# A change to a kernel

A Trainium2 kernel in raw Bass. Each change is traced through the code before it is run; then its result is given, and at the end why.

## The inputs

From the reference program:

~~~python
kernel_name = 'mk_gnn_resnorm_d2_gnn_r32_424d79'
~~~

The reference program's inputs, by name, type and shape:

~~~text
x: float32 [3125, 128]
src: int32 [100000]
dst: int32 [100000]
edge_type_9: int32 [100000]
L0_gnn_W_msg: float32 [128, 128]
L0_gnn_b_msg: float32 [128]
L0_gnn_edge_embed: float32 [9, 128]
L0_gnn_W_ih: float32 [384, 128]
L0_gnn_W_hh: float32 [384, 128]
L0_gnn_b_ih: float32 [384]
L0_gnn_b_hh: float32 [384]
L1_gnn_w_self1: float32 [128, 256]
L1_gnn_w_neigh1: float32 [128, 256]
L1_gnn_b1: float32 [256]
L1_gnn_w_self2: float32 [256, 128]
L1_gnn_w_neigh2: float32 [256, 128]
L1_gnn_b2: float32 [128]
~~~

## The kernel

This version passes the check below. Parts that the changes do not touch are left out, as marked.

~~~python
import concourse.bass as bass
from concourse import mybir
from contextlib import ExitStack
N, E, F, H2, NTYPE = 3125, 100000, 128, 256, 9
P = 128
TILES = -(-N // P)
LAST = N - (TILES - 1) * P
LASTW = 64
DW = (TILES - 1) * P + LASTW
CHUNKS = -(-E // P)
FULL = E // P
TAIL = E - FULL * P
U = 6
V = U // 2
SHARES = ((0, 1, 2), (3, 4, 5), (6, 7))
LEAST = len(SHARES)
BATCHES = -(-CHUNKS // U)
assert BATCHES + LEAST < 1 << 10 and LEAST * TILES < BATCHES
LAG = 3
DIVIDE = -(-(1 << 16) // U)
assert all(n * DIVIDE >> 16 == n // U for n in range(CHUNKS + U)) and (CHUNKS + U) * DIVIDE < 1 << 24
CP = CHUNKS + LEAST * U
assert (BATCHES + LEAST - 1) * U <= CP
DIGITS, GROUPS, BITS = 8, 3, 3
MAIN = GROUPS * P
assert DIGITS * BITS <= 24 and DIGITS * GROUPS == TILES - 1
SPAN = MAIN + (LAST + -LAST % 4)
TURNED = MAIN + P
WIDE = SPAN + NTYPE
ROW = WIDE + -WIDE % 4
RING = 4
PLANES = TURNED + (RING - 1) * MAIN
PAD_DST = 4000
CENTER = N // 2
NC = TILES // 4
PARTS = 3
CUTS = (0, 9, 18, TILES)
EARLY = 4
EARLY_BANKS = (2, 3, 5, 6)
EARLY_CUTS = (0, 7, 13, 19, TILES)
SCRATCH = 2048
def graph_kernel(nc, x, xT, dst_c, dst_t, src_c, src_t, typ_c, typ_t, wmsgT, bmsg, embed, wihT, whhT,
                 bgate, wself1, wneigh1, b1, wself2, wneigh2, b2, x1_dram, y_dram, res_dram, out):
    fp32, bf16, fp16 = mybir.dt.float32, mybir.dt.bfloat16, mybir.dt.float16
    i32, u32 = mybir.dt.int32, mybir.dt.uint32
    ALU, ACT, AX = mybir.AluOpType, mybir.ActivationFunctionType, mybir.AxisListType
    SIZE = {fp32: 4, i32: 4, u32: 4, bf16: 2, fp16: 2}
    ds = bass.ds
    ctx = ExitStack()
    top = [nc.sbuf_base + (-nc.sbuf_base) % 32]
    def nbytes(shape, dt):
        n = SIZE[dt]
        for s in shape[1:]:
            n *= s
        return n + (-n) % 32
    def place(region, name, shape, dt):
        t = nc.alloc_sbuf_tensor_at(name, shape, dt, offset=region[0])
        region[0] += nbytes(shape, dt)
        return t
    def region(size):
        at = top[0]
        top[0] += size + (-size) % 32
        return at
    def sb(name, shape, dt):
        return place(top, name, shape, dt)
    part_bytes = TILES * PARTS * F * 2
    AT_at = region(TILES * DW * 2)
    AT = place([AT_at], "AT", [P, TILES, DW], bf16)
    A_at, B_at, W_at = region(part_bytes), region(part_bytes), region(CP * NTYPE * 2 + TURNED * 4 + 64)
    D_again = AT[:, TILES - 1 - U:TILES - 1, (TILES - 2) * P:(TILES - 1) * P]
    r = [A_at]
    digits = place(r, "digits", [P, PLANES], i32)
    packedT = place(r, "packedT", [P, TURNED], i32)
    S = place(r, "S", [P, U, ROW], bf16)
    D = place(r, "D", [P, U, P], bf16)
    dst2 = place(r, "dst2", [P, CP, 2], fp16)
    assert r[0] <= A_at + part_bytes
    sums_at = A_at + part_bytes - 5 * 2048
    assert all(sums_at + 2048 * (q - 1) >= A_at + 4 * PARTS * F * 2 * q for q in range(1, 6))
    sums = [place([sums_at + 2048 * n], f"sums_{n + 1}", [P, 512], fp32) for n in range(5)]
    late_x = {n: place([at], f"x_{n}", [P, 512], fp32) for n, at in ((1, sums_at - 2048), (3, sums_at + 2048), (5, B_at))}
    r = [AT_at]
    raw_dst, raw_src, raw_typ = (place(r, n, [P, CP], i32) for n in ("raw_dst", "raw_src", "raw_typ"))
    last_i = place(r, "last_i", [TILES, CHUNKS], i32)
    src_high = place(r, "src_high", [P, CP], i32)
    src_low = place(r, "src_low", [P, CP], i32)
    src_digit = place(r, "src_digit", [P, CP], i32)
    typ_h = place(r, "typ_h", [P, CP], fp16)
    passed = place(r, "passed", [TILES, CHUNKS], bf16)
    bmsg_b, emb_s = (place(r, n, [NTYPE, F], fp32) for n in ("bmsg_b", "emb_s"))
# ... lines 91 to 94 left out
    T = place(r, "T", [P, NTYPE, CP], bf16)
    packed = place(r, "packed", [P, TURNED], fp32)
    x1p = place([A_at], "x1p", [P, TILES, PARTS, F], bf16)
    xp = place([B_at], "xp", [P, TILES, PARTS, F], bf16)
    slot = [place([W_at + 2048 * k], f"slot{k}", [P, 512], fp32) for k in range(8)]
    assert W_at + 8 * 2048 <= top[0]
    iota_at = top[0]
    iota_h = sb("iota_h", [P, SPAN], fp16)
    sums.append(place([iota_at], "sums_6", [P, LASTW], fp32))
    tile_off = sb("tile_off", [P, TILES + 1], fp32)
    iota_t = sb("iota_t", [P, 2, P], fp16)
    zero = sb("zero", [P, P], bf16)
    Cn = sb("Cn", [P, 4 * (NC + 1), NTYPE], fp32)
    c_stage = sb("c_stage", [P, 4, NTYPE], fp32)
    count = sb("count", [P, TILES, DIGITS], fp32)
    ident = sb("ident", [P, P], fp32)
    ones = sb("ones", [P, P], fp32)
    thr = sb("thr", [TILES, 1], fp32)
    tcol = sb("tcol", [TILES, 1], fp32)
    at_i = sb("at_i", [1, 32], i32)
    spans = sb("spans", [1, 32], fp32)
    plain = sb("plain", [1, 32], fp32)
    words = sb("words", [1, 32], fp32)
    extra = sb("extra", [1, 32], fp32)
    narrow = sb("narrow", [1, 8], fp32)
    entries = sb("entries", [1, 32], i32)
    verdict = sb("verdict", [P, 1], fp32)
    flag = sb("flag", [1, 4], fp32)
    flag_i = sb("flag_i", [1, 4], i32)
    ideg = sb("ideg", [P, TILES], fp32)
    Z_at = region(15 * F * 4)
# ... lines 126 to 161 left out
    with ctx:
        PS = ctx.enter_context(nc.psum_tensor("PS", [P, 8, 512], fp32))
        sems = {}
        def sem(name):
            if name not in sems:
                sems[name] = ctx.enter_context(nc.semaphore(name))
            return sems[name]
# ... lines 169 to 177 left out
        def tile_entry(eng, t):
            entry = eng.value_load(entries[0:1, ds(t, 1)], min_val=0, max_val=(1 << 20) - 1)
            first = (entry & 1023).with_bounds(min_val=0, max_val=BATCHES)
            more = (entry >> 10).with_bounds(min_val=2, max_val=BATCHES)
            return first, more
        def settle(eng, name):
            eng.sem_inc(sem(name), 1)
        def by_twos(q, start, end):
            return q.with_bounds(min_val=start, max_val=end - 2 + (end - start) % 2)
        def first_chunk(b):
            return (b * U).with_bounds(min_val=0, max_val=CP - U)
        def items_until(t, b, h):
            return b * U + t * (U - 1) + V * (h + 1)
        def is_general(eng):
            return eng.value_load(flag_i[0:1, 0:1], min_val=0, max_val=1)
        def general_rows(dve, v, general):
            def call(n):
                with dve.If(general):
                    if n == 0:
                        dve.wait_ge(sem("g_edges_in"), 96)
                        v.tensor_copy(g_dst[:, :], g_dst_i[:, :])
                        v.tensor_scalar(g_typ[:, :], g_typ_i[:, :], 0.0, float(NTYPE - 1), ALU.max, ALU.min).then_inc(sem("g_start"), 1)
                    else:
                        dve.wait_ge(sem("g_copied"), n)
                        v.memset(flag[:, 2:3], 0.0).then_inc(sem("g_start"), 1)
                    dve.wait_ge(sem("g_start"), n + 1)
                    with dve.Fori(0, CHUNKS) as c:
                        dve.wait_ge(sem("g_used"), c + n * CHUNKS)
                        v.tensor_scalar(g_onehot[:, :], g_iota[:, :], g_dst[:, ds(c, 1)], None, ALU.is_equal).then_inc(sem("g_onehot_set"), 1)
                        if n == 0:
                            v.tensor_scalar(g_rows[:, 0:NTYPE], g_iota[:, 0:NTYPE], g_typ[:, ds(c, 1)], None, ALU.is_equal).then_inc(sem("g_types_set"), 1)
                        else:
                            v.tensor_copy(g_idx[:, :], g_src[:, ds(c, 1)]).then_inc(sem("g_idx_set"), 1)
                with dve.Else():
                    dve.nop()
            return call
        def plane(f):
            at = f % RING
            return (TURNED + (at - 1) * MAIN if at else 0, MAIN if f else TURNED)
        def is_dense(t):
            return isinstance(t, int) and t < LAG
        def s_at(q):
            return sums[q - 1] if q else slot[0]
        def x_at(q):
            return late_x[q] if q % 2 else slot[2]
        def sizes(q):
            return (512, P, 4) if q < NC else (LASTW, LASTW, 1)
        block = ctx.enter_context(nc.Block())
        def is_general_after_flag(eng):
            eng.wait_ge(sem("flag_set"), 1)
            return is_general(eng)
        @block.sync
        def _(sp):
# ... lines 231 to 243 left out
            for to, of in matrices:
                sp.dma_start(to, of).then_inc(sem("matrices_in"), 16)
            general = is_general_after_flag(sp)
            with sp.If(general):
                sp.wait_ge(sem("g_pads_set"), 1)
                for ti, m, t in ((g_dst_i, dst_c, dst_t), (g_src, src_c, src_t), (g_typ_i, typ_c, typ_t)):
                    sp.dma_start(ti[:, 0:FULL], m).then_inc(sem("g_edges_in"), 16)
                    sp.dma_start(ti[0:TAIL, FULL:FULL + 1], t).then_inc(sem("g_edges_in"), 16)
            with sp.Else():
                sp.nop()
            def x_load(q):
                if q == 1:
                    sp.wait_ge(sem("digits_stored"), (TILES + 1) * DIGITS)
                elif q == 3:
                    sp.wait_ge(sem("p1_m_sum"), 3)
                elif q == 5:
                    sp.wait_ge(sem("late_out"), 2)
                elif q:
                    sp.wait_ge(sem("p1_y"), q - 1)
                cols = min(512, N - q * 512)
                sp.dma_start(x_at(q)[:, 0:cols], xT[:, q * 512:q * 512 + cols]).then_inc(sem(f"p1_xT_in{q % 2}"), 16)
            def x1_store(q):
                sp.wait_ge(sem("p1_x1"), q + 1)
                if q < NC:
                    sp.dma_start(x1_dram[q * 512:q * 512 + 512, :].rearrange("(t p) f -> p t f", p=P),
                                 slot[6][:, :].rearrange("p (t f) -> p t f", f=F)).then_inc(sem("p1_x1_out"), 16)
                else:
                    sp.dma_start(x1_dram[q * 512:q * 512 + LASTW, :], slot[6][0:LASTW, 0:F]).then_inc(sem("p1_x1_out"), 16)
# ... lines 272 to 278 left out
            def rows_dma(dram, sl, q, last, store, name):
                if last:
                    at, tile_rows = dram[ds(q * 512, LASTW), :], sl[0:LASTW, 0:F]
                else:
                    at = dram[ds(q * 512, 512), :].rearrange("(t p) f -> p t f", p=P)
                    tile_rows = sl[:, :].rearrange("p (t f) -> p t f", f=F)
                to, of = (at, tile_rows) if store else (tile_rows, at)
                sp.dma_start(to, of).then_inc(sem(name), 16)
            def pass2_store(q, last):
                sp.wait_ge(sem("p2_yf"), q + 1)
                rows_dma(y_dram, slot[4], q, last, True, "p2_y_out")
                sp.wait_ge(sem("p2_res"), q + 1)
                rows_dma(res_dram, slot[5], q, last, True, "p2_res_out")
# ... lines 292 to 303 left out
            def rows_in(q, par, last=False):
                if not isinstance(q, int) or q >= 2:
                    sp.wait_ge(sem("p3_sum"), 3 * (q - 1))
                rows_dma(res_dram, slot[par], q, last, False, f"p3_in{par}")
                rows_dma(x1_dram, slot[2 + par], q, last, False, f"p3_in{par}")
            def rows_out(q, par):
                sp.wait_ge(sem("p3_out"), q + 1)
                rows_dma(out, slot[6 + par], q, False, True, f"p3_stored{par}")
# ... lines 312 to 328 left out
        def _(pool):
# ... lines 330 to 345 left out
            def tile_iota(t, par):
                g.tensor_tensor(iota_t[:, par, :], iota_h[:, 0:P], tile_off[:, ds(t, 1)].to_broadcast([P, P]), ALU.add).then_inc(sem("iota_t_set"), 1)
            g.memset(packed[:, SPAN:], 0.0)
            g.memset(xp[:, TILES - 1, :, :], 0.0).then_inc(sem("xp_zeroed"), 1)
# ... lines 350 to 352 left out
            def type_columns(c0, half):
                where = half * V
                g.tensor_copy(S[:, where:where + V, SPAN:WIDE],
                              T[:, :, ds(c0 + where, V)].rearrange("p k c -> p c k")).then_inc(sem("types_placed"), 1)
            for half in range(2):
                type_columns(0, half)
# ... lines 359 to 385 left out
            def gather(call, table_dram):
                with pool.If(general):
                    with pool.Fori(0, CHUNKS) as c:
                        pool.wait_ge(sem("g_idx_set"), c + (call - 1) * CHUNKS + 1)
                        settle(pool, "pool_settled")
                        g.indirect_dma_start(g_rows[:, :], None, table_dram,
                                             bass.IndirectOffsetOnAxis(ap=g_idx[:, 0:1].bitcast(u32), axis=0)).then_inc(sem("g_rows_in"), 16)
                with pool.Else():
                    pool.nop()
            def low_parts(name, target, q, last):
                rows, k = (LASTW, 1) if last else (P, 4)
                full = slot[6 if name == "p1" else 4][0:rows, 0:k * F].rearrange("p (t f) -> p t f", f=F)
                rest = slot[0 if name == "p1" else 7][0:rows, 0:k * F].rearrange("p (t f) -> p t f", f=F)
                hi, mid, low = (target[0:rows, ds(4 * q, k), n, :] for n in range(PARTS))
                pool.wait_ge(sem(f"{name}_hi"), q + 1)
                g.tensor_tensor(rest, full, hi, ALU.subtract).then_inc(sem(f"{name}_rest"), 1)
                pool.wait_ge(sem(f"{name}_mid"), q + 1)
                g.tensor_tensor(low, rest, mid, ALU.subtract).then_inc(sem(f"{name}_low"), 1)
# ... lines 404 to 425 left out
        def _(dve):
            v = nc.vector
            chain = [0]
            def then(ins):
                chain[0] += 1
                ins.then_inc(sem("dve_chain"), 1)
                dve.wait_ge(sem("dve_chain"), chain[0])
            dve.wait_ge(sem("ends_in"), 16)
            dve.wait_ge(sem("consts"), 1)
            v.tensor_scalar(passed[:, 0:FULL], last_i[:, 0:FULL], thr[:, 0:1], None, ALU.is_lt, ALU.add,
                            accum_out=tcol[:, 0:1]).then_inc(sem("tile_columns"), 1)
            dve.wait_ge(sem("table_rows"), 1)
            then(v.tensor_scalar(at_i[:, 0:TILES], PS[0:1, 6, 0:TILES], float(CHUNKS - 1), float(DIVIDE), ALU.min, ALU.mult))
            then(v.tensor_scalar(at_i[:, 0:TILES], at_i[:, 0:TILES], 16, None, ALU.logical_shift_right))
            then(v.tensor_scalar(at_i[:, TILES:TILES + 1], at_i[:, TILES - 1:TILES], 2.0, float(BATCHES - 1), ALU.add, ALU.max))
            then(v.tensor_tensor(spans[:, 0:TILES], at_i[:, 1:TILES + 1], at_i[:, 0:TILES], ALU.subtract))
            v.tensor_reduce(narrow[:, 0:1], spans[:, 0:TILES], AX.X, ALU.min)
            then(v.scalar_tensor_tensor(out=words[:, 0:TILES], in0=spans[:, 0:TILES], scalar=1024.0, in1=at_i[:, 0:TILES], op0=ALU.mult, op1=ALU.add))
            v.tensor_tensor(extra[:, 0:TILES], words[:, 0:TILES], plain[:, 0:TILES], ALU.subtract)
# ... lines 445 to 448 left out
            dve.wait_ge(sem("src_in"), 32)
            v.tensor_scalar(src_high[:, :], raw_src[:, :], 10, 7, ALU.logical_shift_right, ALU.logical_shift_left)
            v.tensor_scalar(src_low[:, :], raw_src[:, :], P - 1, None, ALU.bitwise_and)
            then(v.tensor_scalar(src_digit[:, :], raw_src[:, :], 7, DIGITS - 1, ALU.logical_shift_right, ALU.bitwise_and))
            v.tensor_tensor(src_col[:, :], src_high[:, :], src_low[:, :], ALU.add)
            v.tensor_scalar(src_w[:, :].bitcast(i32), src_digit[:, :], float(BITS << 23), float(127 << 23), ALU.mult, ALU.add).then_inc(sem("keys_set"), 1)
            dve.wait_ge(sem("typ_in"), 32)
            then(v.tensor_scalar(typ_h[:, :], raw_typ[:, :], 0.0, float(NTYPE - 1), ALU.max, ALU.min))
            for k in range(NTYPE):
                ins = v.tensor_scalar(T[:, k, :], typ_h[:, :], float(k), None, ALU.is_equal)
            ins.then_inc(sem("edges_set"), 1)
            dve.wait_ge(sem("edges_set"), 1)
            def bias_sums():
                dve.wait_ge(sem("weights_in"), 16 * len(weights))
                v.tensor_tensor(rz_b[:, :], gate_b[:, 0:2], gate_b[:, 3:5], ALU.add)
                v.tensor_tensor(emb_b[:, :], emb_s[:, :], bmsg_b[:, :], ALU.add)
            def take_digits(t, some):
                dve.wait_ge(sem("packedT_in"), t + 1)
                for f in some:
                    dve.wait_ge(sem("digits_stored"), t * DIGITS + (f + 1 + DIGITS - RING))
                    at, n = plane(f)
                    v.tensor_scalar(digits[:, at:at + n], packedT[:, 0:n], BITS * f, (1 << BITS) - 1, ALU.logical_shift_right,
                                    ALU.bitwise_and).then_inc(sem("digits_taken"), 1)
            def dst_one_hots(ring, c0, h, par):
                half, chunks = slice(h * V, h * V + V), ds(c0 + h * V, V)
                v.tensor_tensor(ring[:, half, :].rearrange("p u (a b) -> p u a b", b=2),
                                iota_t[:, par, :].rearrange("p (a b) -> p a b", b=2).unsqueeze(1).to_broadcast([P, V, P // 2, 2]),
                                dst2[:, chunks, :].unsqueeze(2).to_broadcast([P, V, P // 2, 2]), ALU.is_equal).then_inc(sem("D_set"), 1)
            def src_one_hots(c0, h, helped=False):
                for u in range(h * V, h * V + V - (1 if helped and h else 0)):
                    v.tensor_scalar(S[:, u, 0:SPAN], iota_h[:, :], src_col[:, ds(c0 + u, 1)], src_w[:, ds(c0 + u, 1)],
                                    ALU.is_equal, ALU.mult).then_inc(sem("S_set"), 2 if helped and u == U - 2 else 1)
            def one_hots(t, b, par, helped, between_halves=lambda: None):
                c0 = first_chunk(b)
                for h in range(2):
                    if h == 1:
                        between_halves()
                    dve.wait_ge(sem("items_done"), items_until(t, b, h))
                    dst_one_hots(D, c0, h, par)
                    src_one_hots(c0, h, helped)
            def edge_rows(t, par, between):
                first, more = tile_entry(dve, t)
                dve.wait_ge(sem("iota_t_set"), t + 1)
                for h in range(2):
                    dst_one_hots(D_again, first_chunk(first), h, par)
                    if isinstance(t, int) and t == 0:
                        src_one_hots(0, h)
                between(0)
                with dve.Fori(1, more) as i:
                    one_hots(t, first + i, par, is_dense(t))
                between(1)
                one_hots(t, first + more, par, is_dense(t), lambda: between(2))
            def x_rest(c):
                dve.wait_ge(sem("x_hi"), c + 1)
                rows, k = (P, 4) if c < NC else (LAST, 1)
                staged = xstage[0:rows, 4 * c:4 * c + k, :]
                v.tensor_tensor(staged, staged, xp[0:rows, 4 * c:4 * c + k, 0, :], ALU.subtract).then_inc(sem("x_rest"), 1)
            def x_low(c):
                dve.wait_ge(sem("x_mid"), c + 1)
                rows, k = (P, 4) if c < NC else (LAST, 1)
                mid, low = (xp[0:rows, 4 * c:4 * c + k, n, :] for n in (1, 2))
                v.tensor_tensor(low, xstage[0:rows, 4 * c:4 * c + k, :], mid, ALU.subtract).then_inc(sem("x_split"), 1)
            def split_x(t, i):
                if t == 0 and i == 2:
                    bias_sums()
                for c in ((0, 1), (2, 3), (4, 5, NC))[i] if t else ():
                    (x_rest if t == 1 else x_low)(c)
            for t in range(LAG):
                edge_rows(t, t % 2, lambda i: split_x(t, i))
            with dve.Fori(LAG, TILES, 2) as t:
                t = by_twos(t, LAG, TILES)
                for n in range(2):
                    edge_rows(t + n, (LAG + n) % 2, lambda i: take_digits(t + n - LAG, SHARES[i]))
            def sum_out(q):
                dve.wait_ge(sem("early_agg"), q + 1)
                bank = EARLY_BANKS[q] if q < EARLY else 0
                v.tensor_copy(s_at(q)[:, :], PS[:, bank, :]).then_inc(sem("sums_out"), 1)
            take_digits(TILES - 3, range(DIGITS))
            dve.wait_ge(sem("tiles_summed"), TILES)
            for q in range(EARLY):
                sum_out(q)
            take_digits(TILES - 2, range(DIGITS))
            take_digits(TILES - 1, range(DIGITS))
            dve.wait_ge(sem("digits_stored"), (TILES + 1) * DIGITS)
            v.tensor_reduce(verdict[:, :], count[:, :, :], AX.XY, ALU.add).then_inc(sem("verdict_set"), 1)
            dve.wait_ge(sem("verdict_sum"), 1)
            then(v.tensor_scalar(flag[:, 0:1], PS[0:1, 7, 0:1], float(E), None, ALU.not_equal))
            v.tensor_copy(flag_i[:, 0:1], flag[:, 0:1]).then_inc(sem("flag_set"), 1)
            general = is_general_after_flag(dve)
            calls = general_rows(dve, v, general)
            calls(0)
            calls(1)
            dve.wait_ge(sem("types_ready"), 1)
            then(v.tensor_reduce(ideg[:, :], Cn[:, 0:TILES, :], AX.X, ALU.add))
            then(v.tensor_scalar(ideg[:, :], ideg[:, :], 1.0, None, ALU.max))
            then(v.reciprocal(ideg[:, :], ideg[:, :]))
            sum_out(EARLY)
            def inverse_degrees(q, w):
                if not isinstance(q, int) or q > 0:
                    dve.wait_ge(sem("p2_deg_sum"), q)
                    dve.wait_ge(sem("p2_low"), q - 1)
                for n in range(-(-w // P)):
                    ins = v.tensor_copy(slot[7][:, n * P:(n + 1) * P], ideg[:, ds(4 * q + n, 1)].to_broadcast([P, P]))
                ins.then_inc(sem("p2_deg_rows"), 1)
            def message_copy(q):
                w = sizes(q)[0]
                dve.wait_ge(sem("p1_m_sum"), q + 1)
                dve.wait_ge(sem("p1_gates"), q)
                v.tensor_copy(slot[1][:, 0:w], PS[:, 3, 0:w]).then_inc(sem("p1_m"), 1)
            def new_input(q):
                w = sizes(q)[0]
                rr, tt = slot[3][:, 0:w], slot[5][:, 0:w]
                dve.wait_ge(sem("p1_gates"), q + 1)
                dve.wait_ge(sem("p1_r"), q + 1)
                dve.wait_ge(sem("p1_y"), q)
                v.scalar_tensor_tensor(out=tt, in0=PS[:, 7, 0:w], scalar=gate_b[:, 5:6], in1=rr, op0=ALU.add, op1=ALU.mult).then_inc(sem("p1_t"), 1)
                dve.wait_ge(sem("p1_t"), 2 * q + 1)
                v.tensor_tensor(tt, tt, PS[:, 6, 0:w], ALU.add).then_inc(sem("p1_t"), 1)
# ... lines 567 to 576 left out
            def pass1_norm(q):
                _, rows, k = sizes(q)
                dve.wait_ge(sem("p1_yT"), q + 1)
                dve.wait_ge(sem("p1_x1_out"), 16 * q)
                dve.wait_ge(sem("p1_low"), q)
                norm("p1", q, rows, k, lambda n: PS[0:rows, 0, n * F:(n + 1) * F], slot[6], "p1_x1")
# ... lines 583 to 615 left out
            def mean_neighbours(q, w):
                nT = slot[0][:, 0:w]
                dve.wait_ge(sem("p2_deg_sum"), q + 1)
                v.tensor_copy(nT, PS[:, 5, 0:w]).then_inc(sem("p2_deg"), 1)
                dve.wait_ge(sem("p2_deg"), q + 1)
                dve.wait_ge(sem("p2_agg"), q + 1)
                v.tensor_tensor(nT, nT, PS[:, 1 if isinstance(q, int) and q == 0 else 0, 0:w], ALU.mult).then_inc(sem("p2_n"), 1)
            def residual(q, last):
                rows, k = (LASTW, 1) if last else (P, 4)
                dve.wait_ge(sem("p2_y_sum"), q + 1)
                dve.wait_ge(sem("p2_res_out"), 16 * q)
                v.tensor_tensor(slot[5][0:rows, 0:k * F].rearrange("p (t f) -> p t f", f=F),
                                PS[0:rows, 4, 0:k * F].rearrange("p (t f) -> p t f", f=F),
                                b2_b[0:rows, :].unsqueeze(1).to_broadcast([rows, k, F]), ALU.add).then_inc(sem("p2_res"), 1)
# ... lines 630 to 644 left out
            def pass3(q, par, last):
# ... lines 646 to 654 left out
                for n in range(k):
                    cols = slice(n * F, (n + 1) * F)
                    ins = v.scalar_tensor_tensor(out=total[:, cols], in0=total[:, cols], scalar=ideg[0:rows, ds(4 * q + n, 1)],
                                                 in1=slot[par][0:rows, cols], op0=ALU.mult, op1=ALU.add)
                ins.then_inc(sem("p3_sum"), 1)
# ... lines 660 to 662 left out
                dve.wait_ge(sem(f"p3_stored{par}"), (q - par) * 8)
                norm("p3", q, rows, k, lambda n: total[:, n * F:(n + 1) * F], slot[6 + par], "p3_out")
            with dve.Fori(0, NC, 2) as q:
                q = by_twos(q, 0, NC)
                pass3(q, 0, False)
                pass3(q + 1, 1, False)
            pass3(NC, 0, True)
        @block.tensor
        def _(pe):
            mm = nc.tensor.matmul
            pe.wait_ge(sem("consts"), 1)
            pe.wait_ge(sem("tile_columns"), 1)
            mm(PS[0:1, 6, 0:TILES], tcol[:, 0:1], ident[0:TILES, 0:TILES], start=True, stop=True).then_inc(sem("table_rows"), 1)
            mm(PS[:, 7, 0:16], zero[:, :], zero[:, 0:16], start=True, stop=True).then_inc(sem("items_done"), U)
            zeros = zero[:, 0:1].to_broadcast([P, 512])
            def early_sum(q, j0, j1):
                pe.wait_ge(sem("digits_stored"), (4 * q + 5) * DIGITS)
                if j0 == 0:
                    pe.wait_ge(sem("x_split"), NC + 1)
                bank = EARLY_BANKS[q] if q < EARLY else 0
                for j in range(j0, j1):
                    for s in range(PARTS):
                        ins = mm(PS[:, bank, :], xp[:, j, s, :], AT[:, j, q * 512:q * 512 + 512],
                                 start=(j == 0 and s == 0), stop=(j == TILES - 1 and s == PARTS - 1))
                if j1 == TILES:
                    ins.then_inc(sem("early_agg"), 1)
            def early_piece(t, n):
                q, r = divmod(t - LAG - 4, 4)
                if 0 <= q < EARLY:
                    j0, j1 = EARLY_CUTS[r:r + 2]
                    early_sum(q, j0 + (j1 - j0) * n // LEAST, j0 + (j1 - j0) * (n + 1) // LEAST)
            def turn_tile(t):
                pe.wait_ge(sem("packed_out"), t + 1)
                if not isinstance(t, int) or t > 0:
                    pe.wait_ge(sem("packedT_in"), t)
                for g in range(GROUPS + 1):
                    ins = nc.tensor.transpose(PS[:, 4, g * P:(g + 1) * P], packed[:, g * P:(g + 1) * P], ident[:, :])
                ins.then_inc(sem("turned"), 1)
            def count_tile(t, par):
                first, more = tile_entry(pe, t)
                if t >= 2:
                    pe.wait_ge(sem("packed_out"), t - 1)
                def one_pass(k, b, ring, helped, opens=False, closes=False, between_halves=lambda: None):
                    for u in range(U):
                        if u == V:
# ... lines 708 to 764 left out
            def agg_staged(name, q, w, bank=0):
                pe.wait_ge(sem(f"{name}_sum_staged"), q + 1)
                for n in range(-(-w // P)):
                    rows = min(P, w - n * P)
                    ins = nc.tensor.transpose(PS[:, bank, n * P:n * P + rows], g_stage[0:rows, n, :], ident[0:rows, 0:rows])
                ins.then_inc(sem(f"{name}_agg"), 1)
            def agg_share(name, parts, q, w, share):
                with pe.If(general):
                    if share == 2:
                        agg_staged(name, q, w)
                    else:
                        pe.nop()
                with pe.Else():
                    for j in range(CUTS[share], CUTS[share + 1]):
                        for s in range(PARTS):
                            ins = mm(PS[:, 0, 0:w], parts[:, j, s, :], AT[:, j, ds(q * 512, w)],
                                     start=(j == 0 and s == 0), stop=(j == TILES - 1 and s == PARTS - 1))
                    if share == 2:
                        ins.then_inc(sem(f"{name}_agg"), 1)
                pe.nop()
            def turn_types(name, q, w):
                pe.wait_ge(sem(f"{name}_types_staged"), q + 1)
                for n in range(-(-w // P)):
                    rows = min(P, w - n * P)
                    ins = nc.tensor.transpose(PS[0:NTYPE, 2, n * P:n * P + rows], c_stage[0:rows, n, :], ident[0:rows, 0:rows])
                ins.then_inc(sem(f"{name}_typeT"), 1)
            def messages(q):
                w = sizes(q)[0]
                if q >= 5:
                    pe.wait_ge(sem("late_out"), 2)
                if q:
                    pe.wait_ge(sem("p1_m"), q)
                mm(PS[:, 3, 0:w], wmsg_s[:, :], s_at(q)[:, 0:w], start=True, stop=False)
                pe.wait_ge(sem("p1_c"), q + 1)
                mm(PS[:, 3, 0:w], emb_b[:, :], slot[7][0:NTYPE, 0:w], start=False, stop=True).then_inc(sem("p1_m_sum"), 1)
# ... lines 800 to 812 left out
            def rows_back(q):
                w = sizes(q)[0]
                pe.wait_ge(sem("p1_y"), q + 1)
                pe.wait_ge(sem("p1_x1"), q)
                for n in range(-(-w // P)):
                    rows = min(P, w - n * P)
                    ins = nc.tensor.transpose(PS[0:rows, 0, n * P:(n + 1) * P], slot[4][:, n * P:n * P + rows], ident[:, :])
                ins.then_inc(sem("p1_yT"), 1)
            def late_sum(q, j0, j1):
                w = sizes(q)[0]
                if q == NC - 1 and j0 == 0:
                    pe.wait_ge(sem("late_out"), 1)
                with pe.If(general):
                    if j1 == TILES:
                        pe.sem_inc(sem("late_agg"), 1)
                    else:
                        pe.nop()
                with pe.Else():
                    for j in range(j0, j1):
                        for s in range(PARTS):
                            ins = mm(PS[:, 1, 0:w], xp[:, j, s, :], AT[:, j, q * 512:q * 512 + w],
                                     start=(j == 0 and s == 0), stop=(j == TILES - 1 and s == PARTS - 1))
                    if j1 == TILES:
                        ins.then_inc(sem("late_agg"), 1)
                pe.nop()
            def agg(name, parts, q, w, between):
                if not isinstance(q, int) or q > 1:
                    pe.wait_ge(sem("p2_n"), q)
                for share in range(3):
                    agg_share(name, parts, q, w, share)
                    between[share]()
            pe.wait_ge(sem("digits_stored"), (TILES + 1) * DIGITS)
            pe.wait_ge(sem("types_ready"), 1)
            pe.wait_ge(sem("sums_out"), EARLY + 1)
            with pe.If(general):
                for q in range(NC + 1):
                    w = sizes(q)[0]
                    if q >= 2:
                        pe.wait_ge(sem("g_filled"), q - 1)
                    for n in range(-(-w // P)):
                        rows = min(P, w - n * P)
                        ins = nc.tensor.transpose(PS[:, q % 2, n * P:n * P + rows], g_sum[0:rows, 4 * q + n, :], ident[0:rows, 0:rows])
                    ins.then_inc(sem("g_turned"), 1)
                pe.wait_ge(sem("g_filled"), NC + 1)
            with pe.Else():
                pe.nop()
            def p2_first(j0, j1):
                pe.wait_ge(sem("late_out"), 2)
                pe.wait_ge(sem("p1_low"), -(-j1 // 4))
                with pe.If(general):
                    pe.nop()
                with pe.Else():
                    for j in range(j0, j1):
                        for s in range(PARTS):
                            mm(PS[:, 1, :], x1p[:, j, s, :], AT[:, j, 0:512], start=(j == 0 and s == 0), stop=False)
                pe.nop()
            fills = {0: (lambda: late_sum(NC, 0, TILES), lambda: late_sum(NC - 1, 0, 4)),
                     1: (lambda: late_sum(NC - 1, 4, 9), lambda: late_sum(NC - 1, 9, 13)),
                     2: (lambda: late_sum(NC - 1, 13, 18), lambda: late_sum(NC - 1, 18, 22)),
# ... lines 872 to 874 left out
                     6: (lambda: p2_first(15, 18), lambda: p2_first(18, 20))}
            pe.wait_ge(sem("matrices_in"), 16 * len(matrices))
            turn_types("p1", 0, 512)
            messages(0)
# ... lines 879 to 903 left out
            def degrees(q, w):
                pe.wait_ge(sem("p2_deg_rows"), q + 1)
                if not isinstance(q, int) or q > 0:
                    pe.wait_ge(sem("p2_deg"), q)
                for n in range(-(-w // P)):
                    rows = min(P, w - n * P)
                    ins = nc.tensor.transpose(PS[:, 5, n * P:n * P + rows], slot[7][0:rows, n * P:(n + 1) * P], ident[0:rows, 0:rows])
                ins.then_inc(sem("p2_deg_sum"), 1)
            def hidden(q, w):
                pe.wait_ge(sem("p2_n"), q + 1)
                pe.wait_ge(sem("p2_x1c"), q + 1)
                pe.wait_ge(sem("p2_h"), 2 * q)
                for a in range(2):
                    mm(PS[:, 6 + a, 0:w], ws1[:, a, :], slot[3][:, 0:w], start=True, stop=False)
                    mm(PS[:, 6 + a, 0:w], wn1[:, a, :], slot[0][:, 0:w], start=False, stop=True).then_inc(sem("p2_h_sum"), 1)
# ... lines 919 to 940 left out
            def p2_step(q, w):
                def inputs():
                    hidden(q - 1, 512)
                    chunk_inputs(q, w)
                agg("p2", x1p, q, w, [inputs, lambda: degrees(q, w), lambda: second(q - 1, 512)])
# ... lines 946 to 969 left out
            def rows_staged(n, rows, q, par, done):
                mm(PS[0:rows, 4 * par + n, 0:F], ident[:, 0:rows], g_sum[:, ds(4 * q + n, 1), :].rearrange("p a f -> p (a f)"), start=True, stop=True)
                ins = mm(PS[0:rows, 4 * par + n, F:PARTS * F], zero[:, 0:rows], zero[:, 0:1].to_broadcast([P, (PARTS - 1) * F]), start=True, stop=True)
                if done:
                    ins.then_inc(sem("p3_agg"), 1)
# ... lines 975 to 991 left out
            with pe.Else():
                for n in range(4):
                    for j in range(begun, TILES):
                        ins = mm(PS[:, n, 0:PARTS * F], AT[:, j, n * P:n * P + P], xp[:, j, :, :].rearrange("p s f -> p (s f)"),
                                 start=False, stop=(j == TILES - 1))
                ins.then_inc(sem("p3_agg"), 1)
# ... lines 998 to 1002 left out
                agg_rows(q + 1, 1, False)
            agg_rows(NC, 0, True)
        @block.scalar
        def _(act):
            a = nc.scalar
            def packed_out(t, par):
                act.wait_ge(sem("tiles_summed"), t + 1)
                act.wait_ge(sem("turned"), t)
                a.activation(packed[:, 0:SPAN], PS[:, par, 0:SPAN], ACT.Copy)
                a.activation(Cn[:, ds(t, 1), :].rearrange("p a k -> p (a k)"), PS[:, par, SPAN:SPAN + NTYPE], ACT.Copy).then_inc(sem("packed_out"), 1)
            def packedT_in(t):
                act.wait_ge(sem("turned"), t + 1)
                act.wait_ge(sem("digits_taken"), t * DIGITS)
                a.activation(packedT[:, :], PS[:, 4, :], ACT.Copy).then_inc(sem("packedT_in"), 1)
            def store_digits(t, w, some=range(DIGITS)):
                for f in some:
                    act.wait_ge(sem("digits_taken"), t * DIGITS + f + 1)
                    at, n = plane(f)
                    a.activation(AT[:, f:f + n // P * DIGITS - DIGITS + 1:DIGITS, ds(t * P, w)],
                                 digits[:, at:at + n].rearrange("p (g m) -> p g m", m=P)[:, :, 0:w], ACT.Copy,
                                 accum_out=count[:, ds(t, 1), f:f + 1].rearrange("p a b -> p (a b)")).then_inc(sem("digits_stored"), 1)
            for c in range(NC + 1):
                rows, k = (P, 4) if c < NC else (LAST, 1)
                act.wait_ge(sem(f"x_in{c}"), 16)
                if c == NC:
                    act.wait_ge(sem("xp_zeroed"), 1)
                a.activation(xp[0:rows, 4 * c:4 * c + k, 0, :], xstage[0:rows, 4 * c:4 * c + k, :], ACT.Copy).then_inc(sem("x_hi"), 1)
            act.sem_inc(sem("digits_stored"), DIGITS)
            act.wait_ge(sem("keys_set"), 1)
            a.activation(src_wn[:, :], src_w[:, :], ACT.Copy, scale=-1.0).then_inc(sem("negated"), 1)
            act.wait_ge(sem("negated"), 1)
            act.wait_ge(sem("entries_set"), 1)
            def last_rows(t, b, done):
                c = first_chunk(b) + (U - 1)
                near = apart[:, ds(b & 1, 1), :].rearrange("p a s -> p (a s)")
                a.activation(near, iota_h[:, :], ACT.Abs, scale=-1.0, bias=src_col[:, ds(c, 1)]).then_inc(sem("apart_set"), 1)
                act.wait_ge(sem("apart_set"), done)
                act.wait_ge(sem("items_done"), items_until(t, b, 1))
                a.activation(S[:, U - 1, 0:SPAN], near, ACT.Relu, scale=src_wn[:, ds(c, 1)], bias=src_w[:, ds(c, 1)]).then_inc(sem("S_last_set"), 1)
            def x_mid(c):
                rows, k = (P, 4) if c < NC else (LAST, 1)
                act.wait_ge(sem("x_rest"), c + 1)
                a.activation(xp[0:rows, 4 * c:4 * c + k, 1, :], xstage[0:rows, 4 * c:4 * c + k, :], ACT.Copy).then_inc(sem("x_mid"), 1)
            def tile_steps(t, par):
                if not isinstance(t, int) or t >= LAG:
                    for share in SHARES:
                        store_digits(t - LAG, P, share)
                if not isinstance(t, int) or t >= 1:
                    packed_out(t - 1, par)
                if not isinstance(t, int) or t >= 2:
                    packedT_in(t - 2)
            for t in range(LAG):
                first, more = tile_entry(act, t)
                last_rows(t, first + 1, first + 1)
                tile_steps(t, (t - 1) % 2)
                if t == 2:
                    for c in range(NC + 1):
                        x_mid(c)
                with act.Fori(2, more + 1) as i:
                    last_rows(t, first + i, first + i)
            act.wait_ge(sem("x_split"), NC + 1)
            with act.Fori(LAG, TILES, 2) as t:
                t = by_twos(t, LAG, TILES)
                for n in range(2):
                    tile_steps(t + n, n)
            packed_out(TILES - 1, (TILES - 1) % 2)
            store_digits(TILES - 3, P)
            packedT_in(TILES - 2)
            store_digits(TILES - 2, P)
            packedT_in(TILES - 1)
            store_digits(TILES - 1, LASTW)
            general = is_general_after_flag(act)
            def general_out(n):
# ... lines 1076 to 1088 left out
            act.wait_ge(sem("packed_out"), TILES)
            a.activation(sd[:, 0:1], eps[:, :], ACT.Copy).then_inc(sem("types_ready"), 1)
            general_out(1)
            def sqrt_var(name, q, rows, k):
                act.wait_ge(sem(f"{name}_norm"), 3 * q + 2)
                a.activation(sd[0:rows, 0:k], meanvar[0:rows, 0:k, 1:2].rearrange("p t a -> p (t a)"), ACT.Sqrt, bias=eps[0:rows, :]).then_inc(sem(f"{name}_sd"), 1)
            def high_parts(name, target, full, rest, q, last):
                rows, k = (LASTW, 1) if last else (P, 4)
                if last:
                    act.wait_ge(sem("x1p_zeroed" if name == "p1" else "xp_zeroed"), 1)
                a.activation(target[0:rows, ds(4 * q, k), 0, :], full[0:rows, 0:k * F].rearrange("p (t f) -> p t f", f=F), ACT.Copy).then_inc(sem(f"{name}_hi"), 1)
                act.wait_ge(sem(f"{name}_rest"), q + 1)
                a.activation(target[0:rows, ds(4 * q, k), 1, :], rest[0:rows, 0:k * F].rearrange("p (t f) -> p t f", f=F), ACT.Copy).then_inc(sem(f"{name}_mid"), 1)
            def stage_types(name, q):
                a.activation(c_stage[:, :, :], Cn[:, ds(4 * q, 4), :], ACT.Copy).then_inc(sem(f"{name}_types_staged"), 1)
            def stage_sums(name, q):
                settle(act, "act_settled")
                with act.If(general):
                    a.activation(g_stage[:, :, :], g_sum[:, ds(4 * q, 4), :], ACT.Copy).then_inc(sem(f"{name}_sum_staged"), 1)
                with act.Else():
                    act.nop()
            def types_out(q):
                w = sizes(q)[0]
                act.wait_ge(sem("p1_typeT"), q + 1)
                act.wait_ge(sem("p1_m_sum"), q)
                a.activation(slot[7][0:NTYPE, 0:w], PS[0:NTYPE, 2, 0:w], ACT.Copy).then_inc(sem("p1_c"), 1)
            def late_out(n, q):
                w = sizes(q)[0]
                act.wait_ge(sem("late_agg"), n)
                act.wait_ge(sem("iota_t_set"), TILES + 1)
                with act.If(general):
                    act.sem_inc(sem("late_out"), 1)
                with act.Else():
                    a.activation(s_at(q)[:, 0:w], PS[:, 1, 0:w], ACT.Copy).then_inc(sem("late_out"), 1)
            def gate_functions(q):
                w = sizes(q)[0]
# ... lines 1125 to 1131 left out
            def normed(q):
                _, rows, k = sizes(q)
                sqrt_var("p1", q, rows, k)
                act.wait_ge(sem("p1_x1"), q + 1)
                high_parts("p1", x1p, slot[6], slot[0], q, q == NC)
            with act.If(general):
                for q in range(NC + 1):
                    w = sizes(q)[0]
                    act.wait_ge(sem("g_turned"), q + 1)
                    a.activation(s_at(q)[:, 0:w], PS[:, q % 2, 0:w], ACT.Copy).then_inc(sem("g_filled"), 1)
            with act.Else():
                act.nop()
# ... lines 1144 to 1163 left out
            def inputs_out(q, w):
                act.wait_ge(sem("p2_x1T"), q + 1)
                act.wait_ge(sem("p2_h_sum"), 2 * q)
                a.activation(slot[3][:, 0:w], PS[:, 2 if isinstance(q, int) and q == 0 else 1, 0:w], ACT.Copy).then_inc(sem("p2_x1c"), 1)
            def relu_rows(q, w):
                act.wait_ge(sem("p2_y_sum"), q)
                for n, sl in enumerate((slot[1], slot[6])):
                    act.wait_ge(sem("p2_h_sum"), 2 * q + n + 1)
                    a.activation(sl[:, 0:w], PS[:, 6 + n, 0:w], ACT.Relu, bias=b1_s[:, n:n + 1]).then_inc(sem("p2_h"), 1)
            def second_out(q, last):
                rows, k = (LASTW, 1) if last else (P, 4)
                act.wait_ge(sem("p2_y_sum"), q + 1)
                act.wait_ge(sem("p2_y_out"), 16 * q)
                act.wait_ge(sem("p2_low"), q)
                a.activation(slot[4][0:rows, 0:k * F], PS[0:rows, 3, 0:k * F], ACT.Copy).then_inc(sem("p2_yf"), 1)
                act.wait_ge(sem("p2_yf"), q + 1)
                high_parts("p2", xp, slot[4], slot[7], q, last)
# ... lines 1181 to 1198 left out
def kernel(**inputs):
# ... lines 1200 to 1216 left out
    args = [nc.dram_tensor(k, v.shape, mybir.dt.from_np(v.dtype), kind="ExternalInput").ap() for k, v in arrays.items()]
    fp32 = mybir.dt.float32
    scratch = [nc.dram_tensor(k, (DW, F), fp32, kind="Internal").ap() for k in ("x1_rows", "y_rows", "res_rows")]
    out = nc.dram_tensor("out_rows", (N, F), fp32, kind="ExternalOutput").ap()
# ... lines 1221 to 1223 left out
~~~

## The check

Each version is built for the chip and then run in the instruction-level simulator with its race detector on. The run must end, and the outputs must be finite and agree with the reference within bounds. A version can fail by a data race, a semaphore race, a deadlock, NaN or inf, wrong values, a read of memory that it has not written, or a refusal by the build. The simulator fills memory that was never written with NaN and refuses most reads of bytes that still belong to an earlier tile.

## Change 1, to the kernel above

~~~diff
--- before.py
+++ after.py
@@ -12,8 +12,7 @@
 TAIL = E - FULL * P
 U = 6
 V = U // 2
-SHARES = ((0, 1, 2), (3, 4, 5), (6, 7))
-LEAST = len(SHARES)
+LEAST = 3
 BATCHES = -(-CHUNKS // U)
 assert BATCHES + LEAST < 1 << 10 and LEAST * TILES < BATCHES
 LAG = 3
@@ -28,8 +27,12 @@
 TURNED = MAIN + P
 WIDE = SPAN + NTYPE
 ROW = WIDE + -WIDE % 4
-RING = 4
-PLANES = TURNED + (RING - 1) * MAIN
+WORDS = 3
+LANES = 3
+STORES = LANES + 1
+MASK = sum(((1 << BITS) - 1) << (BITS * WORDS * lane) for lane in range(LANES))
+assert WORDS * LANES >= DIGITS and BITS * WORDS * LANES <= 27 and MASK < 1 << 24
+assert all(8 * lane <= BITS * WORDS * lane and BITS * WORDS * lane + BITS <= 8 * lane + 8 for lane in range(LANES))
 PAD_DST = 4000
 CENTER = N // 2
 NC = TILES // 4
@@ -42,9 +45,9 @@
 def graph_kernel(nc, x, xT, dst_c, dst_t, src_c, src_t, typ_c, typ_t, wmsgT, bmsg, embed, wihT, whhT,
                  bgate, wself1, wneigh1, b1, wself2, wneigh2, b2, x1_dram, y_dram, res_dram, out):
     fp32, bf16, fp16 = mybir.dt.float32, mybir.dt.bfloat16, mybir.dt.float16
-    i32, u32 = mybir.dt.int32, mybir.dt.uint32
+    i32, u32, u8 = mybir.dt.int32, mybir.dt.uint32, mybir.dt.uint8
     ALU, ACT, AX = mybir.AluOpType, mybir.ActivationFunctionType, mybir.AxisListType
-    SIZE = {fp32: 4, i32: 4, u32: 4, bf16: 2, fp16: 2}
+    SIZE = {u8: 1, fp32: 4, i32: 4, u32: 4, bf16: 2, fp16: 2}
     ds = bass.ds
     ctx = ExitStack()
     top = [nc.sbuf_base + (-nc.sbuf_base) % 32]
@@ -69,7 +72,8 @@
     A_at, B_at, W_at = region(part_bytes), region(part_bytes), region(CP * NTYPE * 2 + TURNED * 4 + 64)
     D_again = AT[:, TILES - 1 - U:TILES - 1, (TILES - 2) * P:(TILES - 1) * P]
     r = [A_at]
-    digits = place(r, "digits", [P, PLANES], i32)
+    digit_bytes = place([r[0]], "digit_bytes", [P, WORDS, GROUPS + 1, P, 4], u8)
+    digits = place(r, "digits", [P, WORDS, TURNED], i32)
     packedT = place(r, "packedT", [P, TURNED], i32)
     S = place(r, "S", [P, U, ROW], bf16)
     D = place(r, "D", [P, U, P], bf16)
@@ -106,7 +110,7 @@
     zero = sb("zero", [P, P], bf16)
     Cn = sb("Cn", [P, 4 * (NC + 1), NTYPE], fp32)
     c_stage = sb("c_stage", [P, 4, NTYPE], fp32)
-    count = sb("count", [P, TILES, DIGITS], fp32)
+    count = sb("count", [P, TILES, STORES], fp32)
     ident = sb("ident", [P, P], fp32)
     ones = sb("ones", [P, P], fp32)
     thr = sb("thr", [TILES, 1], fp32)
@@ -211,9 +215,6 @@
                 with dve.Else():
                     dve.nop()
             return call
-        def plane(f):
-            at = f % RING
-            return (TURNED + (at - 1) * MAIN if at else 0, MAIN if f else TURNED)
         def is_dense(t):
             return isinstance(t, int) and t < LAG
         def s_at(q):
@@ -253,7 +254,7 @@
                 sp.nop()
             def x_load(q):
                 if q == 1:
-                    sp.wait_ge(sem("digits_stored"), (TILES + 1) * DIGITS)
+                    sp.wait_ge(sem("digits_stored"), (TILES + 1) * STORES)
                 elif q == 3:
                     sp.wait_ge(sem("p1_m_sum"), 3)
                 elif q == 5:
@@ -462,12 +463,12 @@
                 dve.wait_ge(sem("weights_in"), 16 * len(weights))
                 v.tensor_tensor(rz_b[:, :], gate_b[:, 0:2], gate_b[:, 3:5], ALU.add)
                 v.tensor_tensor(emb_b[:, :], emb_s[:, :], bmsg_b[:, :], ALU.add)
-            def take_digits(t, some):
+            def take_digits(t):
                 dve.wait_ge(sem("packedT_in"), t + 1)
-                for f in some:
-                    dve.wait_ge(sem("digits_stored"), t * DIGITS + (f + 1 + DIGITS - RING))
-                    at, n = plane(f)
-                    v.tensor_scalar(digits[:, at:at + n], packedT[:, 0:n], BITS * f, (1 << BITS) - 1, ALU.logical_shift_right,
+                dve.wait_ge(sem("digits_stored"), t * STORES + STORES)
+                for word in range(WORDS):
+                    n = MAIN if word else TURNED
+                    v.tensor_scalar(digits[:, word, 0:n], packedT[:, 0:n], BITS * word, MASK, ALU.logical_shift_right,
                                     ALU.bitwise_and).then_inc(sem("digits_taken"), 1)
             def dst_one_hots(ring, c0, h, par):
                 half, chunks = slice(h * V, h * V + V), ds(c0 + h * V, V)
@@ -518,18 +519,18 @@
             with dve.Fori(LAG, TILES, 2) as t:
                 t = by_twos(t, LAG, TILES)
                 for n in range(2):
-                    edge_rows(t + n, (LAG + n) % 2, lambda i: take_digits(t + n - LAG, SHARES[i]))
+                    edge_rows(t + n, (LAG + n) % 2, lambda i: i or take_digits(t + n - LAG))
             def sum_out(q):
                 dve.wait_ge(sem("early_agg"), q + 1)
                 bank = EARLY_BANKS[q] if q < EARLY else 0
                 v.tensor_copy(s_at(q)[:, :], PS[:, bank, :]).then_inc(sem("sums_out"), 1)
-            take_digits(TILES - 3, range(DIGITS))
+            take_digits(TILES - 3)
             dve.wait_ge(sem("tiles_summed"), TILES)
             for q in range(EARLY):
                 sum_out(q)
-            take_digits(TILES - 2, range(DIGITS))
-            take_digits(TILES - 1, range(DIGITS))
-            dve.wait_ge(sem("digits_stored"), (TILES + 1) * DIGITS)
+            take_digits(TILES - 2)
+            take_digits(TILES - 1)
+            dve.wait_ge(sem("digits_stored"), (TILES + 1) * STORES)
             v.tensor_reduce(verdict[:, :], count[:, :, :], AX.XY, ALU.add).then_inc(sem("verdict_set"), 1)
             dve.wait_ge(sem("verdict_sum"), 1)
             then(v.tensor_scalar(flag[:, 0:1], PS[0:1, 7, 0:1], float(E), None, ALU.not_equal))
@@ -676,7 +677,7 @@
             mm(PS[:, 7, 0:16], zero[:, :], zero[:, 0:16], start=True, stop=True).then_inc(sem("items_done"), U)
             zeros = zero[:, 0:1].to_broadcast([P, 512])
             def early_sum(q, j0, j1):
-                pe.wait_ge(sem("digits_stored"), (4 * q + 5) * DIGITS)
+                pe.wait_ge(sem("digits_stored"), (4 * q + 5) * STORES)
                 if j0 == 0:
                     pe.wait_ge(sem("x_split"), NC + 1)
                 bank = EARLY_BANKS[q] if q < EARLY else 0
@@ -841,7 +842,7 @@
                 for share in range(3):
                     agg_share(name, parts, q, w, share)
                     between[share]()
-            pe.wait_ge(sem("digits_stored"), (TILES + 1) * DIGITS)
+            pe.wait_ge(sem("digits_stored"), (TILES + 1) * STORES)
             pe.wait_ge(sem("types_ready"), 1)
             pe.wait_ge(sem("sums_out"), EARLY + 1)
             with pe.If(general):
@@ -1012,22 +1013,24 @@
                 a.activation(Cn[:, ds(t, 1), :].rearrange("p a k -> p (a k)"), PS[:, par, SPAN:SPAN + NTYPE], ACT.Copy).then_inc(sem("packed_out"), 1)
             def packedT_in(t):
                 act.wait_ge(sem("turned"), t + 1)
-                act.wait_ge(sem("digits_taken"), t * DIGITS)
+                act.wait_ge(sem("digits_taken"), t * WORDS)
                 a.activation(packedT[:, :], PS[:, 4, :], ACT.Copy).then_inc(sem("packedT_in"), 1)
-            def store_digits(t, w, some=range(DIGITS)):
-                for f in some:
-                    act.wait_ge(sem("digits_taken"), t * DIGITS + f + 1)
-                    at, n = plane(f)
-                    a.activation(AT[:, f:f + n // P * DIGITS - DIGITS + 1:DIGITS, ds(t * P, w)],
-                                 digits[:, at:at + n].rearrange("p (g m) -> p g m", m=P)[:, :, 0:w], ACT.Copy,
-                                 accum_out=count[:, ds(t, 1), f:f + 1].rearrange("p a b -> p (a b)")).then_inc(sem("digits_stored"), 1)
+            def store_digits(t, w):
+                for lane in range(LANES):
+                    n = min(WORDS, DIGITS - WORDS * lane)
+                    act.wait_ge(sem("digits_taken"), t * WORDS + n)
+                    a.activation(AT[:, 0:TILES - 1, ds(t * P, w)].rearrange("p (g f) m -> p f g m", f=DIGITS)[:, WORDS * lane:WORDS * lane + n, :, :],
+                                 digit_bytes[:, 0:n, 0:GROUPS, 0:w, lane], ACT.Copy, scale=2.0 ** (8 * lane - BITS * WORDS * lane),
+                                 accum_out=count[:, ds(t, 1), lane:lane + 1].rearrange("p a b -> p (a b)")).then_inc(sem("digits_stored"), 1)
+                a.activation(AT[:, TILES - 1, ds(t * P, w)], digit_bytes[:, 0, GROUPS, 0:w, 0], ACT.Copy,
+                             accum_out=count[:, ds(t, 1), LANES:LANES + 1].rearrange("p a b -> p (a b)")).then_inc(sem("digits_stored"), 1)
             for c in range(NC + 1):
                 rows, k = (P, 4) if c < NC else (LAST, 1)
                 act.wait_ge(sem(f"x_in{c}"), 16)
                 if c == NC:
                     act.wait_ge(sem("xp_zeroed"), 1)
                 a.activation(xp[0:rows, 4 * c:4 * c + k, 0, :], xstage[0:rows, 4 * c:4 * c + k, :], ACT.Copy).then_inc(sem("x_hi"), 1)
-            act.sem_inc(sem("digits_stored"), DIGITS)
+            act.sem_inc(sem("digits_stored"), STORES)
             act.wait_ge(sem("keys_set"), 1)
             a.activation(src_wn[:, :], src_w[:, :], ACT.Copy, scale=-1.0).then_inc(sem("negated"), 1)
             act.wait_ge(sem("negated"), 1)
@@ -1045,8 +1048,7 @@
                 a.activation(xp[0:rows, 4 * c:4 * c + k, 1, :], xstage[0:rows, 4 * c:4 * c + k, :], ACT.Copy).then_inc(sem("x_mid"), 1)
             def tile_steps(t, par):
                 if not isinstance(t, int) or t >= LAG:
-                    for share in SHARES:
-                        store_digits(t - LAG, P, share)
+                    store_digits(t - LAG, P)
                 if not isinstance(t, int) or t >= 1:
                     packed_out(t - 1, par)
                 if not isinstance(t, int) or t >= 2:
~~~

### Trace

1. Hunks in order.
 - SHARES is removed and LEAST = 3 becomes a literal.
 - RING and PLANES are removed. WORDS = 3, LANES = 3, STORES = 4 and MASK are added, with asserts.
 - u8 is added to the dtypes and to SIZE.
 - `digits` becomes [P, 3, 512] i32, with `digit_bytes` [P, 3, 4, 128, 4] u8 at the same address.
 - `count` becomes [P, 25, 4].
 - `plane` is removed.
 - The sync wait in `x_load(1)`, PE's waits in `early_sum` and before the passes, and DVE's wait before `verdict` scale by STORES.
 - `take_digits` makes three masked words per tile, and the loop calls it at between(0) only.
 - `packedT_in` waits `t * WORDS`.
 - `store_digits` becomes three lane stores plus one store for AT row 24. ACT's initial `sem_inc` becomes STORES.

2. Constants. TILES = 25, MAIN = 384, TURNED = 512, SPAN = 440, DW = 3136, and LEAST was len(SHARES) = 3, so it is unchanged. MASK = 7 + 7·512 + 7·262144 = 1838599, below 2^24. The op pair is still shift then `bitwise_and`. The Trainium skill's page on DVE scalar operands states that such raw-bit operations are exact on the 32-bit lane.

3. Does the bit arithmetic select the right digit? Word w is `(packedT >> 3w) & MASK`, and lane l holds bits 9l to 9l+2, which are original bits 3(w + 3l). So f = w + 3l.
 - Lane 0 sits at bits 0-2 of byte 0. Lane 1 sits at bits 9-11, which is byte 1 shifted by one. Lane 2 sits at bits 18-20, which is byte 2 shifted by two.
 - Each byte equals digit·2^l, at most 28. The scale `2.0 ** (8 * lane - BITS * WORDS * lane)` is 1, 1/2, 1/4, which gives the digit exactly, and 0 to 7 is exact in bf16.
 - Byte l of a little-endian word is `digit_bytes[..., lane]`. Byte 3 is never read.

4. Does each digit land on its AT row? The old rows were f, f+8, f+16, and 24 also for f = 0. The new view splits 0:24 as `(g f)` with f=8, so row = 8g + f, sliced `WORDS * lane:WORDS * lane + n`.
 - Lane 0 gives f = 0,1,2, lane 1 gives 3,4,5, and lane 2 has n = min(3, 8−6) = 2 and gives 6,7. The spurious f = 8 is skipped.
 - In order, output dimension f matches input word, g matches group and m matches column: shapes [128, n, 3, w] on both sides.
 - Row 24 comes from word 0, group 3, lane 0, shape [128, w], as before.

5. Is any unwritten byte read? Word 0 is taken over 512 columns, words 1 and 2 over 384. Lane stores read groups 0:3 only, and the row-24 store reads group 3 of word 0 only. `n = MAIN if word else TURNED` writes every byte that is read. For `count`, lanes 0, 1, 2 and index LANES = 3 are each written for t = 0..24, so the reduce over [P, 25, 4] meets nothing unwritten. Its total still covers the same digits once each.

6. Are the operands legal? Input steps are 2048, 512 and 4 bytes of u8 in SBUF. Output steps are 3136, 25088 and 1 elements, and 25088 fits the 16-bit step field named in the SBUF page of the Trainium skill (the old step was also 25088). That is dim 0 plus three element dims, inside the 4-D layout. `ACT.Copy` with a float scale already occurs for `src_wn`. The accumulator output stays fp32 [P, 1]. A 1-byte operand may start at any byte.

7. Semaphore counts by hand. ACT starts `digits_stored` at 4 and each tile adds 4. Each take adds 3 to `digits_taken`.
 - take(0): needs packedT_in 1 and digits_stored 4, which the initial increment gives. It ends at digits_taken 3. store(0) waits 3, 3, 2, then stores row 24, ending at 8.
 - take(10): needs 44 = 4 + 10·4, so all four stores of tile 9 have finished reading `digits`. store(10) waits 33, 33, 32. The weaker third wait is harmless because it follows the 33.
 - take(24): needs 100, and store(24) with w = 64 ends at 104 = (TILES + 1)·STORES, which x_load(1), DVE and PE await.
 - packedT_in(t) waits 3t, so all takes of tile t−1 have read packedT before it is overwritten.
 Only ACT increments `digits_stored` and only DVE increments `digits_taken`, so the counts are unambiguous.

8. Can the lost four-plane ring make a cycle? At t, DVE's between(0) calls take(t−3). It waits packedT_in t−2, done in ACT's tile_steps(t−1), and stores through tile t−4, which precede that copy in the same tile_steps.
 - Those stores need take(t−4), made in edge_rows(t−1), already behind DVE. packed_out(t−2) needs tiles_summed t−1, and DVE finished tile t−2's one-hots two tiles back.
 - The old share 0 already waited on the same packedT_in value, and the new store wait adds only work earlier in ACT's queue.
 - `lambda i: i or take_digits(...)` calls only for i = 0; later calls return a number and do nothing.
 - First trip: t = 3, take(0) needs packedT_in(0), made at tile_steps(2).
 - Tail: tile_steps(24) does store(21) and packedT_in(22), which take(22) needs; then store(22), packedT_in(23), take(23), and likewise 24. count_tile, which places turn_tile, is partly left out; its printed waits are not altered.

9. early_sum. At q = 3 it waits 17·4 = 68, meaning tiles 0..15 are stored, and columns 1536..2047 belong to tiles 12..15. All rows j, row 24 included, are in by then, since row 24's store is the fourth increment.

10. The shrunken layout in A. digits 0..6144, packedT 6144..8192, S 8192..13632 (5424 rounded to 5440), D 13632..15168, dst2 15168..18368, under 19200. What overlays it?
 - sums_1..3 occupy 8960..15104 and are written before take(23) and take(24). They touch S and D only, after `tiles_summed` reaches TILES; packedT ends at 8192, clear of them.
 - sums_4 at 15104..17152 reaches D and dst2, written after the flag by DVE, whose dst2 reads end in its last edge_rows.
 - x_1 at 6912..8960 reaches packedT and the head of S. `x_load(1)` waits 104, which comes after the last packedT read (digits_taken, then store) and after tiles_summed (packed_out(24) precedes the last stores).

11. D_again lies in tile 23's columns of rows 18..23. Tile 23's lane stores write them, but only after take(23), which DVE issues after `tiles_summed` 25. The raw index buffers under AT are consumed before the first take at t = 3, and the store waits on that take's increments.

12. Left-out lines (among them count_tile, general_out, norm) may hold other waits; they are not guessed at. No printed wait still scales these two semaphores by DIGITS.

13. Weighing. Nothing traced breaks a count, a byte or an order. The riskiest new access is ACT's strided u8 read of `digit_bytes` against DVE's rewriting of the single word buffer. It is closed by `dve.wait_ge(sem("digits_stored"), t * STORES + STORES)` and ACT's wait on `t * WORDS + n`. The version is expected to pass, with slight doubt left over the three-dim ACT view.

Verdict before the run: it passes the check (chance of passing: 85 in 100).

### Result

The version read memory that it had not written, or went out of bounds.

~~~text
RuntimeError: Attempt to read data for sbuf tensor digit_bytes_50 (id: 7) accessed memory that's potentially conflicting with
  - digits_51 (line 60, 
~~~

## Trying a fix

The message refuses a read of `digit_bytes_50` (id 7) because its bytes conflict with `digits_51`; "line 60" belongs to the latter's entry, where the message is cut. Change 1 places two tensors at one offset: `place([r[0]], "digit_bytes", ...)` does not advance `r[0]`, so `digits` starts there too, and each spans 6144 bytes. `take_digits` writes the words through `digits`; `store_digits` then reads them through `digit_bytes`, a tensor that nothing ever writes. The counts order write and read, but the bytes belong to another tensor. The `digit_bytes` placement set this off. A repair must make words and bytes two views of one allocation. A bitcast at the definition mends all lane stores and the row-24 store. Other printed overlays are read under the name that wrote them.

~~~diff
--- before.py
+++ after.py
@@ -73,6 +73,6 @@
     D_again = AT[:, TILES - 1 - U:TILES - 1, (TILES - 2) * P:(TILES - 1) * P]
     r = [A_at]
-    digit_bytes = place([r[0]], "digit_bytes", [P, WORDS, GROUPS + 1, P, 4], u8)
     digits = place(r, "digits", [P, WORDS, TURNED], i32)
+    digit_bytes = digits[:, :, :].bitcast(u8).rearrange("p s (g m b) -> p s g m b", m=P, b=4)
     packedT = place(r, "packedT", [P, TURNED], i32)
     S = place(r, "S", [P, U, ROW], bf16)
~~~

Both store forms now read the allocation that `take_digits` writes, so the ownership conflict goes. The view is [P, 3, 4, 128, 4] with byte steps 2048, 512, 4 and 1, as before; no address, count or space total moves. The main risk is the bitcast: the printed ones keep the element size, while this one must widen the last dimension from 512 to 2048. A later fault hidden by the early stop is also possible. Passing remains likely. Chance of passing: 80 in 100.

The patched version passed the check.

The run confirms that one allocation with a byte view ends the refusal and that the widening bitcast builds; no chip run was made. The patch moves no address, count or wait, so it quiets the check while the program does the same as before. It gives up nothing of the change. That the printed bitcasts keep the element size was a guess: the allocations of `src_w` and `g_idx` are left out.

## Why change 1 failed

The rule comes from the stated check: most reads of bytes that belong to another overlapping allocation are refused, whatever the semaphores order. Before the change, `take_digits` wrote and `store_digits` read the same tensor, `digits`, so the rule was met without any special care.

By the code, a chip would read the same SBUF bytes, written by DVE and ordered by `digits_taken`. Only the checker objects; a chip was not run.

The trace in hindsight. Step 5 went wrong. It asked "Is any unwritten byte read?" and answered that `n = MAIN if word else TURNED` "writes every byte that is read". That counts bytes by address and never asks under which name they were written. Step 1 had even noted `digit_bytes` "at the same address", and step 10 checked later tensors laid over this region but not this deliberate alias.

The existing `src_w[:, :].bitcast(i32)` in the same kernel shows a reinterpretation made from one tensor.

Step 13 then named the `digit_bytes` read as the riskiest and closed it with semaphore waits, which order the engines but do not transfer ownership. The arithmetic of steps 3, 4 and 7 recounts correctly.

To carry over. When a change lays two allocations over the same bytes, for instance to give one buffer a second dtype, list the writes and reads under each name: in this simulator most reads through one name of bytes that belong to the other are refused, however well the semaphores order them.
